# Final expert pass: reordered second-layer matmuls, scaling and accumulating stores of the 128-row and 32-row parts

A Trainium2 kernel in raw Bass, reviewed for correctness before it was run.

## The reference

~~~python
import numpy as np
import jax
import jax.numpy as jnp
def _softmax(x, axis=-1):
    return jax.nn.softmax(x, axis=axis)
def _gelu(x):
    return jax.nn.gelu(x, approximate=True)
def _silu(x):
    return jax.nn.silu(x)
def _sigmoid(x):
    return jax.nn.sigmoid(x)
def _layernorm(x, axis=-1, eps=1e-05):
    m = jnp.mean(x, axis=axis, keepdims=True)
    v = jnp.var(x, axis=axis, keepdims=True)
    return (x - m) / jnp.sqrt(v + eps)
def _scatter_add(tgt, idx, src, axis=0):
    return tgt.at[idx].add(src)
def _segment_sum(src, seg, n):
    return jax.ops.segment_sum(src, seg, n)
kernel_name = 'mk_decoder_postln_d1_seqx_r4_727fcc'
def setup_inputs(seed: int=0):
    np.random.seed(seed)
    _w = jnp.asarray
    def _rec_inputs():
        import jax
        import jax.numpy as jnp
        _rk = jax.random.key(seed)
        x = -0.0002928 + 1 * jax.random.normal(jax.random.fold_in(_rk, 1), (8, 256, 256), jnp.float32)
        _lenS = 256 - jax.random.randint(jax.random.fold_in(_rk, 7), (8,), 0, max(1, 256 // 4) + 1, jnp.int32)
        _lenS2 = 256 - jax.random.randint(jax.random.fold_in(_rk, 8), (8,), 0, max(1, 256 // 4) + 1, jnp.int32)
        _ctx_1024P = jax.random.normal(jax.random.fold_in(_rk, 11), (8, 16, 256), jnp.float32)
        _ctx_1024c = jax.random.dirichlet(jax.random.fold_in(_rk, 511), 0.3 * jnp.ones((16,), jnp.float32), (8, 256))
        _ctx_1024t = jnp.einsum('bsk,bkd->bsd', _ctx_1024c, _ctx_1024P)
        _ctx_1024t = _ctx_1024t * jax.lax.rsqrt(jnp.mean(jnp.square(_ctx_1024t)) + 1e-12) * 0.953939
        ctx_1024 = -1.39393e-06 + 0.999914 * (_ctx_1024t + 0.3 * jax.random.normal(jax.random.fold_in(_rk, 611), (8, 256, 256), jnp.float32))
        return (x, ctx_1024)
    x, ctx_1024 = _rec_inputs()
    def _L0_attn_setup():
        import jax, jax.numpy as jnp
        import numpy as np
        B, T, D = (2, 512, 256)
        H, W = (16, 64)
        HD = D // H
        key = jax.random.key(seed)
        ks = jax.random.split(key, 5)
        s = 0.02
        return {'x': jax.random.normal(ks[0], (B, T, D), dtype=jnp.float32), 'Wqkv': jax.random.normal(ks[1], (3 * D, D), dtype=jnp.float32) * s, 'bqkv': jax.random.normal(ks[2], (3 * D,), dtype=jnp.float32) * s, 'Wo': jax.random.normal(ks[3], (D, D), dtype=jnp.float32) * s, 'bo': jax.random.normal(ks[4], (D,), dtype=jnp.float32) * s}
    _L0_attn_all = _L0_attn_setup()
    _L0_attn_in = {k: v for k, v in _L0_attn_all.items() if k in ('Wqkv', 'bqkv', 'Wo', 'bo')}
    del _L0_attn_all
    def _L0_xattn_setup():
        import jax, jax.numpy as jnp
        import numpy as np
        NUM_HEADS = 16
        EMBED = 256
        ATTN = 256
        HEAD_DIM = ATTN // NUM_HEADS
        NEG = -2.0 ** 32 + 1.0
        LN_EPS = 1e-05
        def _layer_norm(x, gamma, beta):
            mu = jnp.mean(x, axis=-1, keepdims=True)
            var = jnp.mean(jnp.square(x - mu), axis=-1, keepdims=True)
            return (x - mu) * jax.lax.rsqrt(var + LN_EPS) * gamma + beta
        key = jax.random.key(seed)
        ks = jax.random.split(key, 12)
        B, S = (2, 512)
        scale_in = 1.0 / np.sqrt(EMBED)
        return {'query': jax.random.normal(ks[0], (B, S, EMBED), jnp.float32), 'key': jax.random.normal(ks[1], (B, S, EMBED), jnp.float32), 'value': jax.random.normal(ks[2], (B, S, EMBED), jnp.float32), 'Wq': jax.random.normal(ks[3], (EMBED, ATTN), jnp.float32) * scale_in, 'bq': jnp.zeros((ATTN,), jnp.float32), 'Wk': jax.random.normal(ks[4], (EMBED, ATTN), jnp.float32) * scale_in, 'bk': jnp.zeros((ATTN,), jnp.float32), 'Wv': jax.random.normal(ks[5], (EMBED, ATTN), jnp.float32) * scale_in, 'bv': jnp.zeros((ATTN,), jnp.float32), 'gamma': jnp.ones((ATTN,), jnp.float32), 'beta': jnp.zeros((ATTN,), jnp.float32)}
    _L0_xattn_all = _L0_xattn_setup()
    _L0_xattn_in = {k: v for k, v in _L0_xattn_all.items() if k in ('Wq', 'bq', 'Wk', 'bk', 'Wv', 'bv', 'gamma', 'beta')}
    del _L0_xattn_all
    def _L0_ffn_setup():
        import jax, jax.numpy as jnp
        import numpy as np
        NUM_GROUPS = 2
        EXPERT_CAPACITY = 160
        NUM_SELECTED = 2
        key = jax.random.key(seed)
        k1, k2, k3, k4 = jax.random.split(key, 4)
        B, S, H, E, F = (4, 512, 256, 8, 1024)
        return {'input_emb': jax.random.normal(k1, (B, S, H), dtype=jnp.float32), 'w_router': jax.random.normal(k2, (H, E), dtype=jnp.float32) * 0.02, 'wi': jax.random.normal(k3, (E, H, F), dtype=jnp.float32) * 0.02, 'wo': jax.random.normal(k4, (E, F, H), dtype=jnp.float32) * 0.02}
    _L0_ffn_all = _L0_ffn_setup()
    _L0_ffn_in = {k: v for k, v in _L0_ffn_all.items() if k in ('w_router', 'wi', 'wo')}
    del _L0_ffn_all
    return {'x': x, 'ctx_1024': ctx_1024, 'L0_attn_Wqkv': _L0_attn_in['Wqkv'], 'L0_attn_bqkv': _L0_attn_in['bqkv'], 'L0_attn_Wo': _L0_attn_in['Wo'], 'L0_attn_bo': _L0_attn_in['bo'], 'L0_xattn_Wq': _L0_xattn_in['Wq'], 'L0_xattn_bq': _L0_xattn_in['bq'], 'L0_xattn_Wk': _L0_xattn_in['Wk'], 'L0_xattn_bk': _L0_xattn_in['bk'], 'L0_xattn_Wv': _L0_xattn_in['Wv'], 'L0_xattn_bv': _L0_xattn_in['bv'], 'L0_xattn_gamma': _L0_xattn_in['gamma'], 'L0_xattn_beta': _L0_xattn_in['beta'], 'L0_ffn_w_router': _L0_ffn_in['w_router'], 'L0_ffn_wi': _L0_ffn_in['wi'], 'L0_ffn_wo': _L0_ffn_in['wo']}
def reference(x, ctx_1024, L0_attn_Wqkv, L0_attn_bqkv, L0_attn_Wo, L0_attn_bo, L0_xattn_Wq, L0_xattn_bq, L0_xattn_Wk, L0_xattn_bk, L0_xattn_Wv, L0_xattn_bv, L0_xattn_gamma, L0_xattn_beta, L0_ffn_w_router, L0_ffn_wi, L0_ffn_wo):
    import jax
    import jax.numpy as jnp
    def _L0_attn_ref(x, Wqkv, bqkv, Wo, bo):
        import jax, jax.numpy as jnp
        import numpy as np
        B, T, D = (2, 512, 256)
        H, W = (16, 64)
        HD = D // H
        b, t, d = x.shape
        qkv = x @ Wqkv.T + bqkv
        qkv = qkv.reshape(b, t, 3, H, HD)
        q = jnp.transpose(qkv[:, :, 0], (0, 2, 1, 3))
        k = jnp.transpose(qkv[:, :, 1], (0, 2, 1, 3))
        v = jnp.transpose(qkv[:, :, 2], (0, 2, 1, 3))
        scores = jnp.einsum('bhid,bhjd->bhij', q, k) / jnp.sqrt(jnp.float32(HD))
        i = jnp.arange(t)[:, None]
        j = jnp.arange(t)[None, :]
        mask = (j <= i) & (j >= i - (W - 1))
        scores = jnp.where(mask, scores, -jnp.inf)
        probs = jax.nn.softmax(scores, axis=-1)
        y = jnp.einsum('bhij,bhjd->bhid', probs, v)
        y = jnp.transpose(y, (0, 2, 1, 3)).reshape(b, t, d)
        return y @ Wo.T + bo
    def _L0_xattn_ref(query, key, value, Wq, bq, Wk, bk, Wv, bv, gamma, beta):
        import jax, jax.numpy as jnp
        import numpy as np
        NUM_HEADS = 16
        EMBED = 256
        ATTN = 256
        HEAD_DIM = ATTN // NUM_HEADS
        NEG = -2.0 ** 32 + 1.0
        LN_EPS = 1e-05
        def _layer_norm(x, gamma, beta):
            mu = jnp.mean(x, axis=-1, keepdims=True)
            var = jnp.mean(jnp.square(x - mu), axis=-1, keepdims=True)
            return (x - mu) * jax.lax.rsqrt(var + LN_EPS) * gamma + beta
        B, S, _ = query.shape
        H, D = (NUM_HEADS, HEAD_DIM)
        q = jax.nn.relu(query @ Wq + bq)
        k = jax.nn.relu(key @ Wk + bk)
        v = jax.nn.relu(value @ Wv + bv)
        qh = q.reshape(B, S, H, D)
        kh = k.reshape(B, S, H, D)
        vh = v.reshape(B, S, H, D)
        scores = jnp.einsum('bqhd,bkhd->bhqk', qh, kh) / jnp.sqrt(jnp.float32(D))
        causal = jnp.tril(jnp.ones((S, S), jnp.bool_))
        scores = jnp.where(causal[None, None], scores, jnp.float32(NEG))
        probs = jax.nn.softmax(scores, axis=-1)
        out = jnp.einsum('bhqk,bkhd->bqhd', probs, vh).reshape(B, S, H * D)
        out = out + q
        return _layer_norm(out, gamma, beta)
    def _L0_ffn_ref(input_emb, w_router, wi, wo):
        import jax, jax.numpy as jnp
        import numpy as np
        NUM_GROUPS = 2
        EXPERT_CAPACITY = 160
        NUM_SELECTED = 2
        B, S, H = input_emb.shape
        E = w_router.shape[1]
        G = NUM_GROUPS
        T = B * S // G
        C = EXPERT_CAPACITY
        K = NUM_SELECTED
        x = input_emb.reshape(G, T, H)
        router_logits = jnp.einsum('gth,he->gte', x.astype(jnp.float32), w_router.astype(jnp.float32))
        router_probs = jax.nn.softmax(router_logits, axis=-1)
        gate, idx = jax.lax.top_k(router_probs, K)
        mask = jax.nn.one_hot(idx, E, dtype=jnp.float32)
        mask_kt = jnp.swapaxes(mask, 1, 2).reshape(G, K * T, E)
        pos = jnp.cumsum(mask_kt, axis=1) * mask_kt - 1.0
        pos = jnp.swapaxes(pos.reshape(G, K, T, E), 1, 2)
        disp_k = jax.nn.one_hot(pos, C, dtype=jnp.float32) * mask[..., None]
        dispatch = disp_k.sum(axis=2)
        combine = jnp.einsum('gtk,gtkec->gtec', gate, disp_k)
        expert_in = jnp.einsum('gtec,gth->egch', dispatch, x)
        h = jax.nn.relu(jnp.einsum('egch,ehf->egcf', expert_in, wi))
        expert_out = jnp.einsum('egcf,efh->egch', h, wo)
        y = jnp.einsum('gtec,egch->gth', combine, expert_out)
        return y.reshape(B, S, H)
    x = _layernorm(x + _L0_attn_ref(x, L0_attn_Wqkv, L0_attn_bqkv, L0_attn_Wo, L0_attn_bo), axis=-1)
    x = _layernorm(x + _L0_xattn_ref(x, ctx_1024, ctx_1024, L0_xattn_Wq, L0_xattn_bq, L0_xattn_Wk, L0_xattn_bk, L0_xattn_Wv, L0_xattn_bv, L0_xattn_gamma, L0_xattn_beta), axis=-1)
    x = _layernorm(x + _L0_ffn_ref(x, L0_ffn_w_router, L0_ffn_wi, L0_ffn_wo), axis=-1)
    return x
_drawn_inputs = setup_inputs
def setup_inputs(seed=0):
    import zlib
    import numpy as np
    out = dict(_drawn_inputs(seed))
    spreads = {'L0_xattn_bq': (0.0, 0.1),
     'L0_xattn_bk': (0.0, 2.0),
     'L0_xattn_bv': (0.0, 0.1),
     'L0_xattn_gamma': (1.0, 0.2),
     'L0_xattn_beta': (0.0, 0.1)}
    factors = {'L0_attn_bqkv': 5.039}
    for name, (base, spread) in spreads.items():
        noise = np.random.default_rng([zlib.crc32(name.encode()), seed]).standard_normal(out[name].shape)
        drawn = base * np.exp(spread * noise) if base else spread * noise
        out[name] = jnp.asarray(drawn.astype(out[name].dtype))
    for name, factor in factors.items():
        out[name] = (out[name] * factor).astype(out[name].dtype)
    return out
~~~

## The kernel before

This version passed the check below.

Parts that the change does not touch are left out, as marked.

~~~python
from contextlib import ExitStack
import concourse.bass as bass
from concourse import mybir
F32 = mybir.dt.float32
BF16 = mybir.dt.bfloat16
U32 = mybir.dt.uint32
ALU = mybir.AluOpType
ACT = mybir.ActivationFunctionType
AX = mybir.AxisListType.X
P = 128
B, T, D = 8, 256, 256
H, HD, WIN = 16, 16, 64
C = D // P
HC = H // C
QT = T // P
NT = B * QT
G = H // 4
Q_SLOTS = (0, 1, 0, 1, 2, 0)
K_SLOTS = (0, 0, 1, 1, 0, 2)
SIDE = len(Q_SLOTS) * 16
KR = 6 * HD
MR = 3
KEYS0 = {"s": 192, "c": 256}
JOBS = 3 * G
E, TOPK, CAP, F = 8, 2, 160, 1024
GROUPS = 2
GB = B // GROUPS
GT = NT // GROUPS
FC = F // P
REST = CAP - P
ZW = 2 * D // 8
NG = E * TOPK * GT
ROW = D + 4
SQUARE = 32
ROW_BLOCKS = CAP // SQUARE
D_GROUPS = P // SQUARE
XE_LOADS = D_GROUPS + 2
TOKENS = NT * P
NO_TOKEN = 1e9
ID, GATE, ID4 = D, D + 1, D + 2
BAD = 4096.0
NEG = -3.0e38
EPS = 1e-5
UNITS = [("s", 0), ("s", 1), ("s", 2), ("s", 3), ("c", 0), ("s", 4), ("c", 1), ("s", 5), ("c", 2), ("s", 6), ("c", 3), ("s", 7),
         ("c", 4), ("c", 5), ("c", 6), ("c", 7)]
UNIT_OF = {u: k for k, u in enumerate(UNITS)}
PAIRS = 4
TOK = 3
X1S = 4
WSLOTS = 4
XES = 5
X_SLOT = (0, 1, 2, 3, 0, 1, 2, 0)
X_TURN = (1, 1, 1, 1, 2, 2, 2, 3)
X_BEFORE = {4: 0, 5: 1, 6: 2, 7: 4}
LOADS = ((-20, "x1"), (-19.9, "x2"), (-19.8, "wv"), (-19.7, "rows"), (-3, "one_s"), (-2, "one_c"), (11.52, "x3"), (11.58, "wo"),
         (24.7, "ck"), (24.75, "c0"), (24.8, "cq"), (38.3, "c1"), (38.4, "cv"), (50.1, "wr"))
CLEARS = (4, 5, 6, 7)
SOONER = {0: 5.1, 1: 3.4, 2: 2}
ROWS_BY_ACT = 12
CLOSING = {
# ... lines 61 to 63 left out
PASSES = [(e, 0) for e in range(E)] + [(e, 1) for e in reversed(range(E))]
# ... lines 65 to 148 left out
PLAN = in_order()
WORK_SEGS = ("QS", "KS", "VS", "KC", "XC", "QC", "VC", "FQ", "XR", "RT", "MT", "YA", "YB", "Y2", "WO", "GP", "H0", "H1", "H2", "EY")
WB = 3
WORK_TURN = {seg[0:2]: (i % WB, i // WB) for i, seg in enumerate(seg for seg in PLAN if seg[0] in WORK_SEGS)}
# ... lines 153 to 157 left out
def attention_and_experts(nc: bass.Bass, a, out):
    with ExitStack() as ctx:
        def sb(name, shape, dt=F32):
            return ctx.enter_context(nc.sbuf_tensor(name, shape, dt))
        def sem(name):
            return ctx.enter_context(nc.semaphore(name))
        def sems(name, n):
            return [sem(f"{name}{i}") for i in range(n)]
        work = [ctx.enter_context(nc.psum_tensor(f"work{i}", [P, 512], F32)) for i in range(WB)]
        nat = [ctx.enter_context(nc.psum_tensor(f"nat{i}", [P, 512], F32)) for i in range(2)]
        byk = [ctx.enter_context(nc.psum_tensor(f"byk{i}", [P, 512], F32)) for i in range(2)]
        pv = ctx.enter_context(nc.psum_tensor("pv", [P, 512], F32))
# ... lines 170 to 198 left out
        PAIR_U = H * T
# ... lines 200 to 249 left out
        wi, wo = [], []
        for i in range(WSLOTS):
            at = i * PAIR_U
            wi.append(arena[:, at:at + C * F].rearrange("p (c n) -> p c n", c=C))
            wo.append(arena[:, at + C * F:at + PAIR_U].rearrange("p (c n) -> p c n", c=FC))
        hT = [flat(xT, "s c t")[:, 0:FC * CAP].rearrange("p (f t) -> p f t", f=FC), flat(ws, "c n")[:, 0:FC * CAP].rearrange("p (f t) -> p f t", f=FC)]
        staged = [flat(vone["s"], "s t h d")[:, i * 2 * ROW:(i + 1) * 2 * ROW] for i in range(3)]
        staged += [flat(parts["q"], "s n c t").bitcast(F32)[:, i * 2 * ROW:(i + 1) * 2 * ROW] for i in range(2)]
        IN_BLOCKS = ROW_BLOCKS * C * SQUARE
        xe = [tile[:, 0:IN_BLOCKS].rearrange("p (b d) -> p b d", b=ROW_BLOCKS) for tile in staged]
        about = [tile[:, IN_BLOCKS:IN_BLOCKS + 2 * (ROW - D)].rearrange("p (t m) -> p t m", t=2) for tile in staged]
        xeT = [flat(tile, "c t")[:, 0:C * CAP].rearrange("p (c t) -> p c t", c=C) for tile in (woT, yn_T)]
        ye = [r["s"], ynat["s"]]
        old_ctx = flat(cT, "s c t")
        last_stats = old_ctx[:, 0:NT * 6].rearrange("p (t s) -> p t s", s=6)
        last_mv = old_ctx[:, NT * 6:NT * 8].rearrange("p (t s) -> p t s", s=2)
        last_rstd, last_log, last_newton, last_shift = (old_ctx[:, NT * i:NT * (i + 1)] for i in (8, 9, 10, 11))
        x_dram = nc.dram_tensor("expert_x", [E * GROUPS * CAP, ROW], F32).ap()
        y_dram = nc.dram_tensor("token_y", [TOKENS + P + P // 4, D], F32).ap()
        ws_in = sem("ws_in"); bias_in = sem("bias_in"); w_s_v_in = sem("w_s_v_in"); rows_in = sem("rows_in"); w_s_o_in = sem("w_s_o_in")
        wc_in = {n: sem(f"w_c_{n}_in") for n in "qkv"}; wr_in = sem("wr_in"); xres_in = sems("xres_in", B)
        x_in = sems("x_in", TOK + 1); c_in = sems("c_in", TOK)
        cleared = sem("cleared"); zeros_ready = sem("zeros_ready")
        ident_ready = sem("ident_ready"); masks_ready = sem("masks_ready"); pool_consts = sem("pool_consts"); ones_in = sems("ones_in", PAIRS)
        v_ones = sem("v_ones"); eps_ready = sem("eps_ready")
        work_full = sems("work_full", WB); work_free = sems("work_free", WB)
        nat_full = sems("nat_full", 2); nat_free = sems("nat_free", 2)
        byk_full = sems("byk_full", 2); exp_ready = sem("exp_ready")
        pv_full = sem("pv_full"); yT_ready = sem("yT_ready")
        part0 = {side: sem(f"part0_{side}") for side in "qk"}
        split = {side: sem(f"split_{side}") for side in "qk"}
        stacked = {side: sems(f"stacked_{side}", PAIRS) for side in "qk"}
        v_sum = sem("v_sum"); v_ready = sem("v_ready")
        mp_ready = sem("mp_ready"); m_rows = sems("m_rows", 2)
        xb_ready = sem("xb_ready"); ynat_ready = sem("ynat_ready")
        x1_ready = sem("x1_ready"); x1b_ready = sem("x1b_ready"); x2_ready = sem("x2_ready")
        var_ready = {n: sem(f"var_ready_{n}") for n in ("s", "c", "out")}
        lnv_ready = {n: sem(f"lnv_ready_{n}") for n in ("s", "c", "out")}
        rstd_ready = {n: sem(f"rstd_ready_{n}") for n in ("s", "c", "out")}
        dve_seq = sem("dve_seq"); pool_seq = sem("pool_seq")
        routed = sem("routed"); gates_ready = sem("gates_ready"); diff_ready = sem("diff_ready"); expd_ready = sem("expd_ready")
        choice_ready = sem("choice_ready"); ids_ready = sem("ids_ready")
        x2_stored = sem("x2_stored"); numbered = sem("numbered"); pool_cols = sem("pool_cols"); shift_ready = sem("shift_ready"); targets = sem("targets"); first_rows = sem("first_rows"); last_scaled = sem("last_scaled")
        put_done = [sems(f"put_done{k}_", 2) for k in range(TOPK)]
        wi_in = sems("wi_in", WSLOTS); wo_in = sems("wo_in", WSLOTS); xe_in = sems("xe_in", XES); xt_ready = sem("xt_ready")
        y_stored = sems("y_stored", 2); got_in = sems("got_in", GB)
        out_ready = sem("out_ready"); out_stored = sem("out_stored")
        def wait(eng, semaphore, value):
            if value > 0:
                eng.wait_ge(semaphore, value)
        def computed(eng, name, k):
            b, n = WORK_TURN[name, k]
            eng.wait_ge(work_full[b], n + 1)
            return work[b]
        def emptied(eng, name, k):
            b, n = WORK_TURN[name, k]
            eng.wait_ge(work_free[b], n + 1)
        def released(name, k):
            return work_free[WORK_TURN[name, k][0]]
        def last_t(eng, k):
            eng.wait_ge(byk_full[(JOBS - 1) % 2], (JOBS * k + JOBS - 1) // 2 + 1)
        def rows_of_maxima(k):
            return mT[0:MR * H, k % 2, :]
        def walk(handlers):
            for name, k, n in PLAN:
                f = handlers.get(name)
                if f is not None:
                    layer, b = UNITS[k]
                    f(k, n, layer, b)
        def x_T(b):
            return xT[:, X_SLOT[b], :, :] if X_SLOT[b] < TOK else cT[:, TOK - 1, :, :]
        block = ctx.enter_context(nc.Block())
        @block.sync
        def _(sp):
# ... lines 324 to 329 left out
            def LC(k, n, layer, b):
                if b == 2:
                    computed(sp, "VS", UNIT_OF["s", 3])
                else:
                    computed(sp, "VC", UNIT_OF["c", b - TOK])
                sp.dma_start(cT[:, b % TOK, :, :], a["ctx_T"][b]).then_inc(c_in[b % TOK], 16)
# ... lines 336 to 344 left out
            def side_k(k, n, layer, b):
                stack_side("k", k)
                if k < PAIRS:
                    if k == 0:
                        sp.wait_ge(pool_cols, 1)
                    sp.dma_start(stack["k", k][KR:KR + MR, :, :].rearrange("p h t -> p (h t)").rearrange("p (a b) -> p a b", b=P),
                                 onesb[0:MR, :].unsqueeze(1).broadcast_to([MR, H * T // P, P])).then_inc(ones_in[k], 16)
# ... lines 352 to 356 left out
            def EL(x, _, layer, b):
# ... lines 358 to 368 left out
                if x >= XES:
                    sp.wait_ge(xt_ready, x - XES + 1)
                    sp.wait_ge(y_stored[(x - XES) % 2], 32 * ((x - XES) // 2 + 1))
                by_block = x_dram[row:row + CAP, :].rearrange("(b r) d -> r b d", r=SQUARE)
                for g in range(D_GROUPS):
# ... lines 374 to 379 left out
            def XS(k, n, layer, b):
                sp.wait_ge(x2_ready, b + 1)
                sp.dma_start(y_v[:, b * QT:(b + 1) * QT, :], xres[:, b * QT:(b + 1) * QT, 0:D]).then_inc(x2_stored, 16)
            def FL(n, c, layer, _):
                b = n * GB + c
                if c == 0:
                    for i in range(2):
                        sp.wait_ge(y_stored[i], 32 * (E // 2) * (n + 1))
                sp.dma_start(xres[:, b * QT:(b + 1) * QT, 0:D], y_v[:, b * QT:(b + 1) * QT, :]).then_inc(got_in[c], 16)
            def FS(n, c, layer, _):
                b = n * GB + c
                sp.wait_ge(out_ready, b + 1)
                if b == B - 1:
                    sp.wait_ge(last_scaled, 1)
                sp.dma_start(out_v[:, b * QT:(b + 1) * QT, :], xres[:, b * QT:(b + 1) * QT, 0:D]).then_inc(out_stored, 16)
            walk({"LX": LX, "LC": LC, "SQ": side_q, "SC": side_q, "SK": side_k, "CK": side_k, "MT": MT, "EL": EL, "XS": XS, "FL": FL, "FS": FS})
            sp.wait_ge(out_stored, 16 * B)
        @block.tensor
        def _(pe):
            def work_job(name, k, emit):
                b, n = WORK_TURN[name, k]
                wait(pe, work_free[b], n)
                emit(work[b]).then_inc(work_full[b], 1)
            def transposes(bank, srcs):
                for i, src in enumerate(srcs):
# ... lines 405 to 474 left out
            def MT(k, n, layer, b):
                pe.wait_ge(mp_ready, k + 1)
                def emit(bank):
                    o = bank[:, :].bitcast(BF16)
                    for t in range(QT):
# ... lines 480 to 528 left out
            def WO(k, n, layer, b):
                if b == 0:
                    pe.wait_ge(w_s_o_in, 16)
                emptied(pe, "Y2", k)
                work_job("WO", k, lambda bank: by_token(bank, woT, 0, yn_T))
            def XR(k, n, layer, b):
# ... lines 535 to 537 left out
            def RT(k, n, layer, b):
                if b == 0:
                    pe.wait_ge(wr_in, 16)
                emptied(pe, "XR", k)
                def emit(bank):
                    for t in range(QT):
                        for c in range(C):
                            last = nc.tensor.matmul(bank[:, t * 8:(t + 1) * 8], x2_T[:, c, t * P:(t + 1) * P], wr[:, c, :],
                                                    start=(c == 0), stop=(c == C - 1))
                    return last
                work_job("RT", k, emit)
            def GP(n, _, layer, b):
                pe.wait_ge(pool_consts, 1)
                pe.wait_ge(choice_ready, n + 1)
                def emit(bank):
                    nc.tensor.matmul(bank[:, 0:NG], tri[:, :], choice[:, n, :], start=True, stop=True)
                    return nc.tensor.matmul(bank[:, NG:2 * NG], onesb[:, :], choice[:, n, :], start=False, stop=True, skip_group_check=True)
                work_job("GP", n, emit)
            def hidden(name, features):
                def handle(x, _, layer, b):
                    e, n = PASSES[x]
                    if name == "H0":
                        pe.wait_ge(wi_in[e % WSLOTS], 16 * weight_turn(e, n))
                        pe.wait_ge(xt_ready, x + 1)
                    def emit(bank):
                        for i, f in enumerate(features):
                            for c in range(C):
                                mm = nc.tensor.matmul(bank[:, i * CAP:(i + 1) * CAP], wi[e % WSLOTS][:, c, f * P:(f + 1) * P],
                                                      xeT[x % 2][:, c, :], start=(c == 0), stop=(c == C - 1))
                        return mm
                    work_job(name, x, emit)
                return handle
            def EY(x, _, layer, b):
                e, n = PASSES[x]
                pe.wait_ge(wo_in[e % WSLOTS], 16 * weight_turn(e, n))
                for name in ("H0", "H1", "H2"):
                    emptied(pe, name, x)
                def emit(bank):
                    for f in range(FC):
                        nc.tensor.matmul(bank[:, 0:D], hT[x % 2][:, f, 0:P], wo[e % WSLOTS][:, f, :], start=(f == 0), stop=(f == FC - 1))
                    for f in range(FC):
                        for j in range(4):
                            mm = nc.tensor.matmul(bank[32 * j:32 * j + REST, D:D + ZW], hT[x % 2][:, f, P:CAP],
                                                  wo[e % WSLOTS][:, f, j * ZW:(j + 1) * ZW], start=(f == 0), stop=(f == FC - 1),
                                                  skip_group_check=True)
                    return mm
                work_job("EY", x, emit)
            pe.wait_ge(ident_ready, 1)
            walk({"QS": QS, "KS": KS, "VS": VS, "KC": KC, "VC": VC, "XC": XC, "QC": QC, "N": N, "MT": MT, "T": T_, "PV": PV,
                  "YA": Y1("YA", 0), "YB": Y1("YB", 1), "FQ": FQ, "Y2": Y2, "WO": WO, "XR": XR, "RT": RT, "GP": GP,
                  "H0": hidden("H0", range(0, 3)), "H1": hidden("H1", range(3, 6)), "H2": hidden("H2", range(6, 8)), "EY": EY})
        @block.scalar
        def _(act):
            nc.scalar.preload_act_table_set("natural_log_exp_and_others")
            def two(bank):
                return bank[:, :].rearrange("p (a b) -> p a b", a=2)
            def biased(dst, name, k, first, func):
                bank = computed(act, name, k)
                for m in range(C):
                    last = nc.scalar.activation(dst[:, m, :], bank[:, m * T:(m + 1) * T], func, bias=bias[:, first + m:first + m + 1])
                return last
            def parts_free(side, k):
                if k >= 2:
                    act.wait_ge(stacked[side][(k - 2) % PAIRS], SIDE * ((k - 2) // PAIRS + 1))
            def QS(k, n, layer, b):
                if b == 0:
                    act.wait_ge(bias_in, 16)
                parts_free("q", k)
                biased(parts["q"][:, k % 2, 0, :, :], "QS", k, 0, ACT.Identity).then_inc(part0["q"], 1)
            def KS(k, n, layer, b):
                parts_free("k", k)
                biased(parts["k"][:, k % 2, 0, :, :], "KS", k, C, ACT.Identity).then_inc(part0["k"], 1)
            def QC(k, n, layer, b):
# ... lines 611 to 613 left out
                biased(parts["q"][:, k % 2, 0, :, :], "QC", k, 2 * C, ACT.Relu).then_inc(part0["q"], 1)
                biased(fq[:, b % X1S, :, :], "QC", k, 2 * C, ACT.Relu).then_inc(released("QC", k), 1)
            def KC(k, n, layer, b):
                parts_free("k", k)
                if b > 0:
                    act.wait_ge(split["k"], UNIT_OF["c", b - 1] + 1)
                biased(parts["k"][:, k % 2, 0, :, :], "KC", k, 3 * C, ACT.Relu).then_inc(part0["k"], 1)
                biased(fk[:, :, :], "KC", k, 3 * C, ACT.Relu).then_inc(released("KC", k), 1)
            def copy_out(name, dst, prior=None):
                def handle(k, n, layer, b):
                    bank = computed(act, name, k)
                    if prior is not None and b > 0:
                        computed(act, prior, UNIT_OF[layer, b - 1])
                    nc.scalar.activation(dst[:, :, :], two(bank), ACT.Copy).then_inc(released(name, k), 1)
                return handle
            def MT(k, n, layer, b):
                bank = computed(act, "MT", k)
                wait(act, m_rows[k % 2], 16 * (k // 2))
                nc.scalar.activation(mT[:, k % 2, :], bank[0:MR * H, :].bitcast(BF16)[:, 0:T], ACT.Copy).then_inc(released("MT", k), 1)
                if k < ROWS_BY_ACT:
                    emptied(act, "MT", k)
# ... lines 635 to 696 left out
            def WL(i, n, layer, b):
# ... lines 698 to 702 left out
                nc.scalar.dma_start(wi[slot_of], a["ffn_wi"][e]).then_inc(wi_in[slot_of], 16)
                nc.scalar.dma_start(wo[slot_of], a["ffn_wo"][e]).then_inc(wo_in[slot_of], 16)
            def clear(k, n, layer, b):
                if b in CLEARS:
# ... lines 707 to 710 left out
                    nc.scalar.dma_start(x_dram.rearrange("(p n) d -> p n d", p=P)[:, at:at + part, :],
                                        no_rows.unsqueeze(1).broadcast_to([P, part, ROW])).then_inc(cleared, 16)
            def hidden(name, features):
                def handle(x, _, layer, b):
                    bank = computed(act, name, x)
# ... lines 716 to 718 left out
                    nc.scalar.activation(hT[x % 2][:, features[0]:features[-1] + 1, :],
                                         bank[:, 0:n * CAP].rearrange("p (f t) -> p f t", f=n), ACT.Relu).then_inc(released(name, x), 1)
                return handle
            def FR(n, c, layer, _):
# ... lines 723 to 725 left out
            def FN(n, c, layer, _):
                b = n * GB + c
                act.wait_ge(shift_ready, b + 1)
                for t in range(b * QT, (b + 1) * QT - (b == B - 1)):
                    last = nc.scalar.activation(xres[:, t, 0:D], xres[:, t, 0:D], ACT.Identity, bias=last_shift[:, t:t + 1],
# ... lines 731 to 736 left out
        def _(dve):
            V = nc.vector
# ... lines 739 to 744 left out
            V.memset(mp[:, :, :, :], 0.0)
            def split_psum(side, name, k, b, first, rest):
                wait(dve, split[side], k)
                dve.wait_ge(part0[side], k + 1)
# ... lines 749 to 752 left out
                for m in range(C):
                    i = V.scalar_tensor_tensor(out=rest[:, m, :], in0=bank[:, m * T:(m + 1) * T], scalar=bias[:, first + m:first + m + 1],
                                               in1=p[0][:, m, :], op0=ALU.add, op1=ALU.subtract)
                i.then_inc(released(name, k), 1)
                emptied(dve, name, k)
                link(V.tensor_copy(p[1], rest[:, :, :]))
                V.tensor_tensor(p[2], rest[:, :, :], p[1], ALU.subtract).then_inc(split[side], 1)
            def SQ(k, n, layer, b):
                split_psum("q", "QS", k, b, 0, resq)
# ... lines 762 to 782 left out
            def VS(k, n, layer, b):
                v_out("VS", k, layer, b).then_inc(released("VS", k), 1)
            def VC(k, n, layer, b):
                v_out("VC", k, layer, b).then_inc(released("VC", k), 1)
            def N(k, j, layer, b):
                job = JOBS * k + j
# ... lines 789 to 793 left out
                else:
                    w = KEYS0[layer]
                    dst = negm[:, k % 2, 1, 4 * g + 2 * i - 2:4 * g + 2 * i]
                    src = bank[:, 0:2 * w].rearrange("p (h k) -> p h k", h=2)
                V.tensor_reduce(dst, src, AX, ALU.max, negate=True).then_inc(nat_free[job % 2], 1)
            def MP(k, n, layer, b):
                for i in range(2):
# ... lines 801 to 822 left out
            def Y1(name, t):
                def handle(k, n, layer, b):
# ... lines 825 to 829 left out
                    i = V.tensor_tensor(ynat[layer][:, t, :].rearrange("p (h d) -> p h d", h=H), y[:, :, 0:HD],
                                        rec[:, t, :].unsqueeze(2).broadcast_to([P, H, HD]), ALU.mult)
                    i.then_inc(released(name, k), 1)
                    if layer == "s" and t == QT - 1:
                        emptied(dve, "YA", k)
# ... lines 835 to 837 left out
            def FQ(k, n, layer, b):
# ... lines 839 to 841 left out
                for t in range(QT):
# ... lines 843 to 845 left out
                    i = V.tensor_tensor(o, q, y, ALU.add)
                i.then_inc(released("FQ", k), 1)
                emptied(dve, "FQ", k)
                moments("c")
# ... lines 850 to 872 left out
            def WO(k, n, layer, b):
                bank = computed(dve, "WO", k)
                dve.wait_ge(xb_ready, b + 1)
                V.tensor_tensor(r["s"][:, :, :], bank[:, :].rearrange("p (t d) -> p t d", t=QT), xres[:, b * QT:(b + 1) * QT, 0:D],
                                ALU.add).then_inc(released("WO", k), 1)
                emptied(dve, "WO", k)
                moments("s")
# ... lines 880 to 882 left out
            def RT(k, n, layer, b):
                bank = computed(dve, "RT", k)
                V.tensor_copy(logits[:, b * QT:(b + 1) * QT, :], bank[:, 0:QT * 8].rearrange("p (t e) -> p t e", t=QT))\
                    .then_inc(released("RT", k), 1)
            def GA(n, _, layer, b):
                emptied(dve, "RT", UNIT_OF["c", (n + 1) * GB - 1])
                if n == 0:
                    dve.wait_ge(cleared, 16 * len(CLEARS))
                tiles = slice(n * GT, (n + 1) * GT)
                for t in range(n * GT, (n + 1) * GT):
# ... lines 893 to 909 left out
            def GC(n, _, layer, b):
                bank = computed(dve, "GP", n)
                upto, sums = bank[:, 0:NG], bank[:, NG:2 * NG]
                link(V.tensor_tensor_scan(before[:, :], goes_on[:, :], sums, 0.0, ALU.mult, ALU.add))
                link(V.tensor_tensor(before[:, :], before[:, :], sums, ALU.subtract))
                i = V.tensor_tensor(before[:, :], before[:, :], upto, ALU.add)
                i.then_inc(released("GP", n), 1)
                emptied(dve, "GP", n)
                link(V.tensor_tensor(before[:, :], before[:, :], choice[:, n, :], ALU.mult))
                link(V.tensor_reduce(pos[:, n, :], before[:, :].rearrange("p (e kt) -> p kt e", e=E), AX, ALU.add))
                V.tensor_scalar(late[:, n, :], pos[:, n, :], float(CAP), BAD, ALU.is_gt, ALU.mult)
                link(V.tensor_tensor(slot[:, n, :], slot[:, n, :], pos[:, n, :], ALU.add))
                link(V.tensor_tensor(slot[:, n, :], slot[:, n, :], late[:, n, :], ALU.add))
                V.tensor_copy(put[:, n * TOPK * GT:(n + 1) * TOPK * GT], slot[:, n, :]).then_inc(routed, 1)
            def GD(n, _, layer, b):
# ... lines 925 to 927 left out
                link(V.reciprocal(esum[:, tiles], esum[:, tiles]))
                V.tensor_tensor(gates[:, tiles, :], expd[:, tiles, 0:TOPK], esum[:, tiles].unsqueeze(2).broadcast_to([P, GT, TOPK]), ALU.mult)\
                    .then_inc(gates_ready, 1)
            def XT(x, _, layer, b):
                dve.wait_ge(xe_in[x % XES], XE_LOADS * 16 * (x // XES + 1))
                if x == 0:
                    computed(dve, "WO", UNIT_OF["s", B - 1])
                if x >= 2:
                    computed(dve, "H2", x - 2)
                V.transpose(xeT[x % 2].rearrange("p c (b r) -> p b c r", r=SQUARE), xe[x % XES].rearrange("p b (c d) -> p b c d", c=C)).then_inc(xt_ready, 1)
            def H1(x, _, layer, b):
                bank = computed(dve, "H1", x)
                if x >= 2:
                    computed(dve, "EY", x - 2)
                V.tensor_scalar(hT[x % 2][:, 3:6, :], bank[:, 0:3 * CAP].rearrange("p (f t) -> p f t", f=3), 0.0, None, ALU.max)\
                    .then_inc(released("H1", x), 1)
            def EV(x, _, layer, b):
                if x >= 2:
                    dve.wait_ge(y_stored[x % 2], 32 * (x // 2))
                x_e = about[x % XES]
                if x == 0:
                    dve.wait_ge(pool_cols, 1)
                V.tensor_scalar(target[:, x % 2, 0:1], x_e[:, 0, ID - D:ID - D + 1], spare[:, 0:1], None, ALU.min)
                V.tensor_scalar(target[:, x % 2, 1:2], x_e[:, 1, ID4 - D:ID4 - D + 1], quarter[:, :], spare[:, 1:2], ALU.add, ALU.min).then_inc(targets, 1)
                bank = computed(dve, "EY", x)
                V.tensor_scalar(ye[x % 2][:, 0, :], bank[:, 0:D], x_e[:, 0, GATE - D:GATE - D + 1], None, ALU.mult).then_inc(first_rows, 1)
                V.tensor_scalar(ye[x % 2][:, 1, 0:ZW], bank[:, D:D + ZW], x_e[:, 1, GATE - D:GATE - D + 1], None, ALU.mult)\
                    .then_inc(released("EY", x), 1)
            def FM(n, c, layer, _):
                b = n * GB + c
                dve.wait_ge(got_in[c], 16 * (n + 1))
                tiles = range(b * QT, (b + 1) * QT)
                for t in tiles:
                    i = V.bn_stats(last_stats[:, t, :], xres[:, t, 0:D])
                link(i)
                for t in tiles:
                    i = V.bn_aggr(last_mv[:, t, :], last_stats[:, t, :])
                i.then_inc(var_ready["out"], 1)
            def FF(n, c, layer, _):
                b = n * GB + c
                dve.wait_ge(rstd_ready["out"], b + 1)
                tiles = slice(b * QT, (b + 1) * QT)
                newton_step(last_rstd[:, tiles], last_mv[:, tiles, 1], last_newton[:, tiles])
                V.scalar_tensor_tensor(out=last_shift[:, tiles], in0=last_mv[:, tiles, 0], scalar=-1.0, in1=last_rstd[:, tiles],
                                       op0=ALU.mult, op1=ALU.mult).then_inc(shift_ready, 1)
                if b == B - 1:
                    V.tensor_scalar(xres[:, NT - 1, 0:D], xres[:, NT - 1, 0:D], last_mv[:, NT - 1, 0:1], last_rstd[:, NT - 1:NT],
                                    ALU.subtract, ALU.mult).then_inc(last_scaled, 1)
            walk({"LD": LD, "SQ": SQ, "SK": SK, "SC": SC, "VS": VS, "VC": VC, "N": N, "MP": MP, "YA": Y1("YA", 0), "YB": Y1("YB", 1),
                  "FQ": FQ, "L1": L1, "L2": L2, "WO": WO, "L3": L3, "RT": RT, "GA": GA, "GC": GC, "GD": GD,
                  "XT": XT, "H1": H1, "EV": EV, "FM": FM, "FF": FF})
        @block.gpsimd
        def _(pool):
            g_ = nc.gpsimd
            seq = [0]
            def link(ins):
                seq[0] += 1
                ins.then_inc(pool_seq, 1)
                pool.wait_ge(pool_seq, seq[0])
            def keep(m, base, cm, step):
                return g_.affine_select(out=m[:, :, :], in_=m[:, :, :], compare_op=ALU.is_ge, fill=NEG, base=base,
# ... lines 989 to 1012 left out
            link(g_.iota(spare[:, 1:2], [[0, 1]], base=4 * (TOKENS + P), channel_multiplier=1, allow_small_or_imprecise_dtypes=True))
            g_.memset(onesb[:, :], 1.0).then_inc(pool_cols, 1)
            g_.memset(tri[:, :], 1.0)
            g_.memset(goes_on[:, :], 1.0)
# ... lines 1017 to 1024 left out
            g_.iota(xres[:, :, ID4:ID4 + 1], [[4 * P, NT], [0, 1]], base=0, channel_multiplier=4, allow_small_or_imprecise_dtypes=True)\
                .then_inc(numbered, 1)
            def put_gates(tile, tiles, k):
                g_.tensor_copy(xres[:, tile:tile + tiles, GATE], gates[:, tile:tile + tiles, k]).then_inc(ids_ready, 1)
            def CK(k, n, layer, b):
                pool.wait_ge(part0["k"], k + 1)
                emptied(pool, "KC", k)
                wait(pool, split["k"], k)
                p = [parts["k"][:, k % 2, i, :, :] for i in range(3)]
                link(g_.tensor_tensor(resk[:, :, :], fk[:, :, :], p[0], ALU.subtract))
                link(g_.tensor_copy(p[1], resk[:, :, :]))
                g_.tensor_tensor(p[2], resk[:, :, :], p[1], ALU.subtract).then_inc(split["k"], 1)
            def XB(k, n, layer, b):
                pool.wait_ge(xres_in[b], 16)
                if b == 0:
                    pool.wait_ge(rows_in, 16)
                x_b = xres[:, b * QT:(b + 1) * QT, 0:D]
                g_.tensor_tensor(x_b, x_b, bo.unsqueeze(1).broadcast_to([P, QT, D]), ALU.add).then_inc(xb_ready, 1)
            def XA(k, n, layer, b):
                pool.wait_ge(x1_ready, b + 1)
                computed(pool, "XC", k)
                x1_b = x1[:, b % X1S, :, :]
                g_.tensor_tensor(x1_b, x1_b, beta.unsqueeze(1).broadcast_to([P, QT, D]), ALU.add).then_inc(x1b_ready, 1)
            def VC(k, n, layer, b):
                emptied(pool, "VC", k)
                v = vone["c"][:, b % 2, :, :, 0:HD]
                g_.tensor_scalar(v, v, 0.0, None, ALU.max).then_inc(v_ready, 1)
            def GS(n, i, layer, b):
                k, j = divmod(i, GT)
                half = j // (GT // 2)
                tile = n * GT + j
                if i == 0:
                    pool.wait_ge(routed, n + 1)
                    pool.wait_ge(gates_ready, n + 1)
                    pool.wait_ge(x2_ready, GB * (n + 1))
                    if n == 0:
                        pool.wait_ge(numbered, 1)
                        pool.wait_ge(cleared, 16 * len(CLEARS))
                    put_gates(tile, GT, 0)
                    pool.wait_ge(ids_ready, 3 * n + 1)
                if k == 1 and j % (GT // 2) == 0:
                    pool.wait_ge(put_done[0][half], GT // 2 * 16 * (n + 1))
                    put_gates(tile, GT // 2, 1)
                    pool.wait_ge(ids_ready, 3 * n + half + 2)
                col = n * (TOPK * GT) + i
                pool.indirect_dma_start(out=x_dram, out_offset=bass.IndirectOffsetOnAxis(ap=put[:, col:col + 1], axis=0),
                                        in_=xres[:, tile, :], in_offset=None, bounds_check=E * GROUPS * CAP - 1, oob_is_err=False)\
                    .then_inc(put_done[k][half], 16)
            def ES(x, _, layer, b):
                pool.wait_ge(first_rows, x + 1)
                pool.wait_ge(targets, x + 1)
                if x % E == 0:
                    pool.wait_ge(x2_stored, 16 * GB * (x // E + 1))
                if x > 0:
                    pool.wait_ge(y_stored[(x - 1) % 2], 32 * ((x - 1) // 2 + 1))
                pool.indirect_dma_start(out=y_dram, out_offset=bass.IndirectOffsetOnAxis(ap=target[:, x % 2, 0:1], axis=0),
                                        in_=ye[x % 2][:, 0, :], in_offset=None, compute_op=ALU.add).then_inc(y_stored[x % 2], 16)
                emptied(pool, "EY", x)
                pool.indirect_dma_start(out=y_dram.rearrange("n (j d) -> (n j) d", j=4),
                                        out_offset=bass.IndirectOffsetOnAxis(ap=target[:, x % 2, 1:2], axis=0),
                                        in_=ye[x % 2][:, 1, 0:ZW], in_offset=None, compute_op=ALU.add).then_inc(y_stored[x % 2], 16)
            walk({"CK": CK, "XB": XB, "XA": XA, "VC": VC, "GS": GS, "ES": ES})
def by_partition(a):
    import numpy as np
    n, m = a.shape
    return np.ascontiguousarray(a.reshape(n // P, P, m).transpose(1, 0, 2))
def by_block_of_32(a):
    import numpy as np
    m = a.shape[1]
    return np.ascontiguousarray(a.reshape(D_GROUPS, C, SQUARE, m).transpose(0, 2, 1, 3).reshape(P, C, m))
def by_place_in_head(a):
    import numpy as np
    shape = a.shape[:-1]
    return np.ascontiguousarray(np.moveaxis(a.reshape(shape + (HC, C, HD)), (-3, -2, -1), (-1, -3, -2)).reshape(shape + (D,)))
def laid_out(i):
    import numpy as np
    w, bqkv = i["L0_attn_Wqkv"].T, i["L0_attn_bqkv"]
    biases = [by_place_in_head(v).reshape(C, P) for v in (bqkv[0:D], bqkv[D:2 * D], i["L0_xattn_bq"], i["L0_xattn_bk"])]
    return {
        "x": i["x"],
        "x_T": np.ascontiguousarray(i["x"].reshape(B, T, C, P).transpose(0, 3, 2, 1)),
        "ctx_T": np.ascontiguousarray(i["ctx_1024"].reshape(B, T, C, P).transpose(0, 3, 2, 1)),
        "w_s_qk": by_partition(np.concatenate([by_place_in_head(w[:, 0:D]), by_place_in_head(w[:, D:2 * D])], axis=1)),
        "w_s_v": by_partition(w[:, 2 * D:3 * D]),
        "w_s_o": by_partition(i["L0_attn_Wo"].T),
# ... lines 1110 to 1118 left out
def kernel(**inputs):
# ... lines 1120 to 1124 left out
    for name, array in laid_out({name: np.asarray(array) for name, array in inputs.items()}).items():
        arrays[f"in_{name}"] = np.ascontiguousarray(array)
        a[name] = nc.dram_tensor(f"in_{name}", array.shape, mybir.dt.from_np(array.dtype), kind="ExternalInput").ap()
    out = nc.dram_tensor("out", [B, T, D], F32, kind="ExternalOutput").ap()
# ... lines 1129 to 1132 left out
~~~

## The change

The last expert pass has nothing after it to hide its tail, so this version overlaps more of it. PE starts the 128-row product as soon as the first hidden features are ready. It then computes the 32-row remainder, and finishes the 128-row product while DVE scales the remainder and Pool issues its accumulating store. All earlier passes keep their order.

~~~diff
--- before.py
+++ after.py
@@ -288,9 +288,9 @@
         rstd_ready = {n: sem(f"rstd_ready_{n}") for n in ("s", "c", "out")}
         dve_seq = sem("dve_seq"); pool_seq = sem("pool_seq")
         routed = sem("routed"); gates_ready = sem("gates_ready"); diff_ready = sem("diff_ready"); expd_ready = sem("expd_ready")
         choice_ready = sem("choice_ready"); ids_ready = sem("ids_ready")
-        x2_stored = sem("x2_stored"); numbered = sem("numbered"); pool_cols = sem("pool_cols"); shift_ready = sem("shift_ready"); targets = sem("targets"); first_rows = sem("first_rows"); last_scaled = sem("last_scaled")
+        x2_stored = sem("x2_stored"); numbered = sem("numbered"); pool_cols = sem("pool_cols"); shift_ready = sem("shift_ready"); targets = sem("targets"); first_rows = sem("first_rows"); last_rest = sem("last_rest"); rest_scaled = sem("rest_scaled"); last_scaled = sem("last_scaled")
         put_done = [sems(f"put_done{k}_", 2) for k in range(TOPK)]
         wi_in = sems("wi_in", WSLOTS); wo_in = sems("wo_in", WSLOTS); xe_in = sems("xe_in", XES); xt_ready = sem("xt_ready")
         y_stored = sems("y_stored", 2); got_in = sems("got_in", GB)
         out_ready = sem("out_ready"); out_stored = sem("out_stored")
@@ -568,20 +568,32 @@
                     work_job(name, x, emit)
                 return handle
             def EY(x, _, layer, b):
                 e, n = PASSES[x]
+                last = x == len(PASSES) - 1
                 pe.wait_ge(wo_in[e % WSLOTS], 16 * weight_turn(e, n))
-                for name in ("H0", "H1", "H2"):
+                for name in ("H0", "H1") if last else ("H0", "H1", "H2"):
                     emptied(pe, name, x)
-                def emit(bank):
-                    for f in range(FC):
-                        nc.tensor.matmul(bank[:, 0:D], hT[x % 2][:, f, 0:P], wo[e % WSLOTS][:, f, :], start=(f == 0), stop=(f == FC - 1))
+                def rows_128(bank, features):
+                    for f in features:
+                        mm = nc.tensor.matmul(bank[:, 0:D], hT[x % 2][:, f, 0:P], wo[e % WSLOTS][:, f, :], start=(f == 0), stop=(f == FC - 1),
+                                              skip_group_check=True)
+                    return mm
+                def rows_32(bank):
                     for f in range(FC):
                         for j in range(4):
                             mm = nc.tensor.matmul(bank[32 * j:32 * j + REST, D:D + ZW], hT[x % 2][:, f, P:CAP],
                                                   wo[e % WSLOTS][:, f, j * ZW:(j + 1) * ZW], start=(f == 0), stop=(f == FC - 1),
                                                   skip_group_check=True)
                     return mm
+                def emit(bank):
+                    if last:
+                        rows_128(bank, range(0, 3))
+                        emptied(pe, "H2", x)
+                        rows_32(bank).then_inc(last_rest, 1)
+                        return rows_128(bank, range(3, FC))
+                    rows_128(bank, range(FC))
+                    return rows_32(bank)
                 work_job("EY", x, emit)
             pe.wait_ge(ident_ready, 1)
             walk({"QS": QS, "KS": KS, "VS": VS, "KC": KC, "VC": VC, "XC": XC, "QC": QC, "N": N, "MT": MT, "T": T_, "PV": PV,
                   "YA": Y1("YA", 0), "YB": Y1("YB", 1), "FQ": FQ, "Y2": Y2, "WO": WO, "XR": XR, "RT": RT, "GP": GP,
@@ -948,12 +960,18 @@
                 if x == 0:
                     dve.wait_ge(pool_cols, 1)
                 V.tensor_scalar(target[:, x % 2, 0:1], x_e[:, 0, ID - D:ID - D + 1], spare[:, 0:1], None, ALU.min)
                 V.tensor_scalar(target[:, x % 2, 1:2], x_e[:, 1, ID4 - D:ID4 - D + 1], quarter[:, :], spare[:, 1:2], ALU.add, ALU.min).then_inc(targets, 1)
+                def rest(bank):
+                    return V.tensor_scalar(ye[x % 2][:, 1, 0:ZW], bank[:, D:D + ZW], x_e[:, 1, GATE - D:GATE - D + 1], None, ALU.mult)
+                if x == len(PASSES) - 1:
+                    dve.wait_ge(last_rest, 1)
+                    rest(work[WORK_TURN["EY", x][0]]).then_inc(rest_scaled, 1)
                 bank = computed(dve, "EY", x)
-                V.tensor_scalar(ye[x % 2][:, 0, :], bank[:, 0:D], x_e[:, 0, GATE - D:GATE - D + 1], None, ALU.mult).then_inc(first_rows, 1)
-                V.tensor_scalar(ye[x % 2][:, 1, 0:ZW], bank[:, D:D + ZW], x_e[:, 1, GATE - D:GATE - D + 1], None, ALU.mult)\
-                    .then_inc(released("EY", x), 1)
+                first = V.tensor_scalar(ye[x % 2][:, 0, :], bank[:, 0:D], x_e[:, 0, GATE - D:GATE - D + 1], None, ALU.mult)
+                first.then_inc(first_rows, 1)
+                if x < len(PASSES) - 1:
+                    rest(bank).then_inc(released("EY", x), 1)
             def FM(n, c, layer, _):
                 b = n * GB + c
                 dve.wait_ge(got_in[c], 16 * (n + 1))
                 tiles = range(b * QT, (b + 1) * QT)
@@ -1070,20 +1088,30 @@
                 pool.indirect_dma_start(out=x_dram, out_offset=bass.IndirectOffsetOnAxis(ap=put[:, col:col + 1], axis=0),
                                         in_=xres[:, tile, :], in_offset=None, bounds_check=E * GROUPS * CAP - 1, oob_is_err=False)\
                     .then_inc(put_done[k][half], 16)
             def ES(x, _, layer, b):
-                pool.wait_ge(first_rows, x + 1)
+                last = x == len(PASSES) - 1
+                def rows_128():
+                    pool.wait_ge(first_rows, x + 1)
+                    pool.indirect_dma_start(out=y_dram, out_offset=bass.IndirectOffsetOnAxis(ap=target[:, x % 2, 0:1], axis=0),
+                                            in_=ye[x % 2][:, 0, :], in_offset=None, compute_op=ALU.add).then_inc(y_stored[x % 2], 16)
+                def rows_32():
+                    pool.indirect_dma_start(out=y_dram.rearrange("n (j d) -> (n j) d", j=4),
+                                            out_offset=bass.IndirectOffsetOnAxis(ap=target[:, x % 2, 1:2], axis=0),
+                                            in_=ye[x % 2][:, 1, 0:ZW], in_offset=None, compute_op=ALU.add).then_inc(y_stored[x % 2], 16)
                 pool.wait_ge(targets, x + 1)
                 if x % E == 0:
                     pool.wait_ge(x2_stored, 16 * GB * (x // E + 1))
                 if x > 0:
                     pool.wait_ge(y_stored[(x - 1) % 2], 32 * ((x - 1) // 2 + 1))
-                pool.indirect_dma_start(out=y_dram, out_offset=bass.IndirectOffsetOnAxis(ap=target[:, x % 2, 0:1], axis=0),
-                                        in_=ye[x % 2][:, 0, :], in_offset=None, compute_op=ALU.add).then_inc(y_stored[x % 2], 16)
-                emptied(pool, "EY", x)
-                pool.indirect_dma_start(out=y_dram.rearrange("n (j d) -> (n j) d", j=4),
-                                        out_offset=bass.IndirectOffsetOnAxis(ap=target[:, x % 2, 1:2], axis=0),
-                                        in_=ye[x % 2][:, 1, 0:ZW], in_offset=None, compute_op=ALU.add).then_inc(y_stored[x % 2], 16)
+                if last:
+                    pool.wait_ge(rest_scaled, 1)
+                    rows_32()
+                    rows_128()
+                else:
+                    rows_128()
+                    emptied(pool, "EY", x)
+                    rows_32()
             walk({"CK": CK, "XB": XB, "XA": XA, "VC": VC, "GS": GS, "ES": ES})
 def by_partition(a):
     import numpy as np
     n, m = a.shape
~~~

## The check

The check is the build for the chip, then a run in the instruction-level simulator with its race detector on. The run must end, and the outputs must be finite and agree with the reference within bounds. The ways it can end:

A. it passes
B. a data race: two accesses to the same memory (SBUF, PSUM or DRAM) that nothing orders, a PSUM bank conflict among them
C. a semaphore race: a wait that different increments can meet, or an increment or clear that is not ordered with a wait and can change what the wait sees
D. deadlock or hang: instructions wait on each other for ever, whether the build finds the cycle, the simulator stops, or the run times out
E. NaN or inf turns up in an output or on the way
F. wrong values: finite, but they differ from the reference by more than the check allows
G. a read of memory that was never written or still holds another tile's data, or an access out of bounds
H. the build refuses the kernel: no space, an operand or instruction that the hardware rules do not allow, or a check of the builder such as low-precision accumulation
I. the chip stops the program with an error

## The review, before the run

Only x = 15 (`PASSES[15]` = expert 0, group 1) changes behaviour. For x < 15, PE, DVE and Pool still run 128 rows, 32 rows, release, then the second store.

**1. PSUM bank shared by PE and DVE (least trusted).**
- One work bank holds both results: `bank[:, 0:D]` is columns 0..255 and `bank[:, D:D + ZW]` is columns 256..319. Both span all four quadrants.
- In the last pass `rows_32(bank).then_inc(last_rest, 1)` releases DVE, and PE goes straight on to `return rows_128(bank, range(3, FC))`. That is five more matmuls into the same bank.
- DVE does `dve.wait_ge(last_rest, 1)` and then reads columns 256..319 over 128 partitions.
- `last_rest` orders this read after the 32-row matmuls. Nothing orders it against the five later writes, because PE waits for no DVE semaphore between them.
- The bytes are disjoint, but the bank and quadrants are the same. The Trainium skill's PSUM page calls this a collision even at disjoint columns, and says to guard by bank × quadrant.
- Before the change, `computed(dve, "EY", x)` put every DVE read after the last matmul. A race detector that knows PSUM banks reports this pair before any value is compared.

**2. Written-bits, an independent fault in the same bank.**
- `rows_128(bank, range(0, 3))` opens the sum with start at f = 0.
- `rows_32` then issues start=True at f = 0 for j = 0..3, once in each quadrant. By the PSUM page, start clears the bits of the whole 2 KiB bank in the quadrants written, so columns 0..255 are cleared too.
- The next 128-row matmul, f = 3 with start=False, finds clear bits and overwrites. Features 0..2 (384 of 1024) vanish from the sum.
- The kernel itself relies on bank-wide clearing: `GP` starts only columns 0..127 and writes 128..255 with start=False. The old `EY` was safe because the 128-row sum had finished before `rows_32` began.
- The new `skip_group_check=True` on `rows_128` exempts these matmuls from a check of open groups.
- Size of the error: h has rms about 0.23, so an expert output is about 0.145 and the gate about 0.2. The lost part is roughly 0.02 rms on up to 128 tokens of a unit-variance output. The fp32 weights and Newton steps suggest bounds tighter than that.

**3. Semaphore counts.**
- `last_rest` and `rest_scaled` each get one increment and one wait for 1.
- `first_rows` reaches 16 and Pool waits for 16. `targets` is unchanged.
- `released("EY", 15)` is no longer incremented. Its only visible waiter, `emptied(pool, "EY", x)`, is skipped for the last pass, and no later work job is visible. No deadlock is apparent.
- `y_stored[1]` still gets 32 per odd pass, 256 in total. `FL` waits for 32·4·2 = 256.

**4. hT.** The first three features need only H0, and the code waits for H0 and H1. `emptied(pe, "H2", x)` stands before `rows_32` reads all eight features. This is safe.

**5. ye and targets.** DVE still waits for `y_stored[x % 2]` before overwriting. Pool's `rest_scaled` and `first_rows` waits cover the two halves of `ye[1]`, and `targets` covers both index columns. This is safe.

**6. DRAM accumulation.** The two stores swap order, but both were already in flight together. They serve different tokens of one expert, and spare rows are distinct. The wait on the previous pass's `y_stored` is kept.

**7. Build, shapes, NaN.** Slices, dtypes and operand shapes are those of the old code. Every PSUM column read has been written, so neither NaN nor an unwritten read is expected.

The change should fail. The question is whether the unordered bank access or the lost partial sum is reported first. The race is met during the run, before outputs are compared. If the detector looks only at overlapping bytes, the result is wrong values.

A 3%, B 55%, C 1%, D 2%, E 1%, F 35%, G 1%, H 1%, I 1%.

Forecast: B

## The result

The version failed with a data race.

~~~text
PsumBankConflict: PSUM bank conflict (core 0): DVE READ(work2) and the earlier PE WRITE(work2) both use PSUM bank 2, partitions 0-31, and nothing orders them: the earlier instruction is PE instruction #3364 and engine DVE is only synchronized with PE instructions through #3359. Two engines may not access one 2048-byte PSUM bank within the same 32-partition quadrant at the same time, reads included and whether or not their bytes overlap (here partitions 0-127 on PE and 0-127 on DVE): the bank is one single-ported RAM per partition and the hardware does not arbitrate. On trn2 the NEFF runs to completion and NRT reports TRAINIUM_NC_ERROR_TYPE_PSUM_COLLISION (NRT_EXEC_COMPLETED_WITH_ERR, code 1004), a colliding read can return corrupted data and a colliding Activation or DVE write is mostly dropped; measured for every pairing of a PE write, an Activation read or write and a DVE read or write in one block, clean across quadrants and across banks. Order the two with a semaphore wait, or put them on different banks. (neuron-cc's scheduler fences such pairs, in a pass concourse does not run; Tile serializes the accesses to each PSUM bank.)
Prior Instruction I-4847 :  PE Matmult out=[dt.float32@work2_set:[[512, 128], [1, 256]]] in=[dt.float32@arena_set+3840:[[16384, 128], [1, 256]], dt.float32@ws_set+1120:[[1536, 128], [1, 128]]] start_tensor_calc=False stop_tensor_calc=True tile_size=(128, 128) tile_position=(0, 0)  update:S[work_full2]++1
Current Instruction I-7811 : DVE TensorScalarPtr wait:S[last_rest]>=1 out=[dt.float32@ynat_s_set+256:[[512, 128], [1, 64]]] in=[dt.float32@work2_set+256:[[512, 128], [1, 64]], dt.float32@v_s_set+325:[[2048, 128], [1, 1]]] op0=AluOpType.mult reverse0=False op1=AluOpType.bypass reverse1=False apply_transpose=False is_tensor_scalar_addr=False is_scalar_tensor_tensor=False is_tensor_tensor_scan=False negate_second_output=False  update:S[rest_scaled]++1
~~~

## The repair

A later version passed the same check. Against the failing version:

~~~diff
--- before.py
+++ after.py
@@ -572,33 +572,34 @@
                 last = x == len(PASSES) - 1
                 pe.wait_ge(wo_in[e % WSLOTS], 16 * weight_turn(e, n))
                 for name in ("H0", "H1") if last else ("H0", "H1", "H2"):
                     emptied(pe, name, x)
                 def rows_128(bank, features):
                     for f in features:
                         mm = nc.tensor.matmul(bank[:, 0:D], hT[x % 2][:, f, 0:P], wo[e % WSLOTS][:, f, :], start=(f == 0), stop=(f == FC - 1),
                                               skip_group_check=True)
                     return mm
-                def rows_32(bank):
+                def rows_32(bank, at):
                     for f in range(FC):
                         for j in range(4):
-                            mm = nc.tensor.matmul(bank[32 * j:32 * j + REST, D:D + ZW], hT[x % 2][:, f, P:CAP],
+                            mm = nc.tensor.matmul(bank[32 * j:32 * j + REST, at:at + ZW], hT[x % 2][:, f, P:CAP],
                                                   wo[e % WSLOTS][:, f, j * ZW:(j + 1) * ZW], start=(f == 0), stop=(f == FC - 1),
                                                   skip_group_check=True)
                     return mm
                 def emit(bank):
                     if last:
                         rows_128(bank, range(0, 3))
                         emptied(pe, "H2", x)
-                        rows_32(bank).then_inc(last_rest, 1)
+                        pe.wait_ge(nat_free[0], JOBS * len(UNITS) // 2)
+                        rows_32(nat[0], 0).then_inc(last_rest, 1)
                         return rows_128(bank, range(3, FC))
                     rows_128(bank, range(FC))
-                    return rows_32(bank)
+                    return rows_32(bank, D)
                 work_job("EY", x, emit)
             pe.wait_ge(ident_ready, 1)
             walk({"QS": QS, "KS": KS, "VS": VS, "KC": KC, "VC": VC, "XC": XC, "QC": QC, "N": N, "MT": MT, "T": T_, "PV": PV,
                   "YA": Y1("YA", 0), "YB": Y1("YB", 1), "FQ": FQ, "Y2": Y2, "WO": WO, "XR": XR, "RT": RT, "GP": GP,
                   "H0": hidden("H0", range(0, 3)), "H1": hidden("H1", range(3, 6)), "H2": hidden("H2", range(6, 8)), "EY": EY})
         @block.scalar
         def _(act):
             nc.scalar.preload_act_table_set("natural_log_exp_and_others")
             def two(bank):
@@ -955,28 +956,28 @@
                     .then_inc(released("H1", x), 1)
             def EV(x, _, layer, b):
                 if x >= 2:
                     dve.wait_ge(y_stored[x % 2], 32 * (x // 2))
                 x_e = about[x % XES]
                 if x == 0:
                     dve.wait_ge(pool_cols, 1)
                 V.tensor_scalar(target[:, x % 2, 0:1], x_e[:, 0, ID - D:ID - D + 1], spare[:, 0:1], None, ALU.min)
                 V.tensor_scalar(target[:, x % 2, 1:2], x_e[:, 1, ID4 - D:ID4 - D + 1], quarter[:, :], spare[:, 1:2], ALU.add, ALU.min).then_inc(targets, 1)
-                def rest(bank):
-                    return V.tensor_scalar(ye[x % 2][:, 1, 0:ZW], bank[:, D:D + ZW], x_e[:, 1, GATE - D:GATE - D + 1], None, ALU.mult)
+                def rest(bank, at):
+                    return V.tensor_scalar(ye[x % 2][:, 1, 0:ZW], bank[:, at:at + ZW], x_e[:, 1, GATE - D:GATE - D + 1], None, ALU.mult)
                 if x == len(PASSES) - 1:
                     dve.wait_ge(last_rest, 1)
-                    rest(work[WORK_TURN["EY", x][0]]).then_inc(rest_scaled, 1)
+                    rest(nat[0], 0).then_inc(rest_scaled, 1)
                 bank = computed(dve, "EY", x)
                 first = V.tensor_scalar(ye[x % 2][:, 0, :], bank[:, 0:D], x_e[:, 0, GATE - D:GATE - D + 1], None, ALU.mult)
                 first.then_inc(first_rows, 1)
                 if x < len(PASSES) - 1:
-                    rest(bank).then_inc(released("EY", x), 1)
+                    rest(bank, D).then_inc(released("EY", x), 1)
             def FM(n, c, layer, _):
                 b = n * GB + c
                 dve.wait_ge(got_in[c], 16 * (n + 1))
                 tiles = range(b * QT, (b + 1) * QT)
                 for t in tiles:
                     i = V.bn_stats(last_stats[:, t, :], xres[:, t, 0:D])
                 link(i)
                 for t in tiles:
                     i = V.bn_aggr(last_mv[:, t, :], last_stats[:, t, :])
~~~

## Why

**The fault.** In the last expert pass two results share one PSUM work bank. The 128-row product takes `bank[:, 0:D]`, columns 0..255. The 32-row remainder takes `bank[:, D:D + ZW]`, columns 256..319. Both cover partitions 0-127.

PE issues these in order:

1. `rows_128(bank, range(0, 3))`
2. `rows_32(bank).then_inc(last_rest, 1)`
3. `return rows_128(bank, range(3, FC))`, which is five more matmuls, f = 3..7

DVE does `dve.wait_ge(last_rest, 1)` and then reads the remainder. That semaphore covers everything up to step 2 and nothing of step 3. PE waits for no DVE semaphore between steps 2 and 3, so the read and the five writes are unordered in one bank.

**The message matches by count.**
- DVE is synchronized through PE instruction #3359, and the conflicting write is #3364. The difference is five, the length of f = 3..7.
- The write's operands name f = 7. `ws_set+1120` is 7 · 160, the last feature of `hT[1]`. `arena_set+3840` is 2048 + 7 · 256, the last row block of `wo[0]`. This fits x = 15, expert 0.
- That write carries `S[work_full2]++1`, the update DVE waits for only afterwards, in `computed(dve, "EY", x)`.
- The DVE side waits for `S[last_rest]>=1` and reads `work2_set+256`, which is column D.

The bytes are disjoint. The message says that overlap of bytes does not matter.

**The repair.** Three lines remove the conflict.
- `rows_32(nat[0], 0).then_inc(last_rest, 1)` puts the remainder in another bank.
- `rest(nat[0], 0).then_inc(rest_scaled, 1)` makes DVE read it there. DVE's early read and PE's five late writes then use different banks.
- `pe.wait_ge(nat_free[0], JOBS * len(UNITS) // 2)` makes the reuse of `nat[0]` safe. JOBS is 12 and there are 16 units, so 192 jobs alternate over two banks and 96 fall on `nat[0]`. `N` increments `nat_free[job % 2]` once per job, so 96 means that `N`'s DVE reads of that bank are all done.

This is a cure, since the shared bank is gone. The `at` parameter only carries the column. Earlier passes still call `rows_32(bank, D)` and `rest(bank, D)`, as before. The semaphores `last_rest` and `rest_scaled`, the split of `rows_128` and Pool's changed store order stand unchanged in the passing version, so none of them had to change for the check to pass.

**A second fault in the same lines.** By the Trainium skill's PSUM page, a starting matmul clears the written-bits of the whole 2 KiB bank in the quadrants it writes. `rows_32` starts once in each of the four quadrants while the 128-row sum is open. Columns 0..255 lose their bits, and f = 3 with start=False then overwrites the sum of f = 0..2. The move to `nat[0]` removes this too.

A repair that only made PE wait for `rest_scaled` before f = 3..7 would order the bank accesses. By that page it would leave the lost partial sum (not run).

**Not settled.** The run stopped at the bank conflict, so no run shows the wrong values of the failing version, or whether they would exceed the bounds. How far the two accesses would overlap in time on a chip is not shown either.

## On a chip

Yes, harm is to be expected. By the Trainium skill's PSUM page, a PE write and a DVE read that meet in one bank and quadrant end the run with status 1004, and the read mostly returns wrong data, even at disjoint columns. By the same page the cleared written-bits would drop the first three feature blocks (384 of 1024 features) from the sum whatever the timing and without an error; neither effect was run on a chip.

## The review in hindsight

The forecast was B, and the cause given is the one reported. The deciding step was: "`last_rest` orders this read after the 32-row matmuls. Nothing orders it against the five later writes, because PE waits for no DVE semaphore between them." The tool's numbers, #3359 and #3364, show exactly that gap of five.

The review also did not stop at disjoint columns. It applied the rule by bank and quadrant, and it noted that the old `computed(dve, "EY", x)` had put every DVE read after the last matmul.

Its second finding, the written-bits cleared by `rows_32` inside an open sum, follows from the PSUM page, and the repair removes it as well. No run shows it separately. The estimate of its size, "roughly 0.02 rms", stays untested, and so does the inference that the check's bounds are tighter. The ordering argument, that the race is met during the run before outputs are compared, was what placed B ahead of F, and the result agrees.

## What to carry to other kernels

When a change lets one engine read part of a PSUM bank early, list every access by another engine to that whole bank in the quadrants read that nothing orders with the read, reads included, and not only accesses to the columns read. A semaphore placed in the middle of a matmul series covers only the matmuls up to it.

When one accumulation is split around another, check whether the inner one starts in the same bank and quadrants, because by the PSUM page its start clears the outer sum's written-bits. If the inner result moves to another bank, check that bank in the same way: whether its earlier accesses are waited for, whether a sum is still open in it, and what uses it next.
